# A change to a kernel

A Trainium2 kernel in Tile for eight cores. Each change is traced through the code before it is run; then its result is given, and at the end why.

## The inputs

From the reference program:

~~~python
kernel_name = 'mk_adaln_d1_jaxref_r8_0d9c51'
~~~

The reference program's inputs, by name, type and shape, before any split over the cores:

~~~text
L0_attn_x: bfloat16 [2, 1024, 256]
L0_attn_Wq: bfloat16 [256, 256]
L0_attn_bq: bfloat16 [256]
L0_attn_Wk: bfloat16 [256, 256]
L0_attn_bk: bfloat16 [256]
L0_attn_Wv: bfloat16 [256, 256]
L0_attn_bv: bfloat16 [256]
L0_attn_Wo: bfloat16 [256, 256]
L0_attn_bo: bfloat16 [256]
L0_ffn_gate_w: bfloat16 [32, 256]
L0_ffn_w1: bfloat16 [32, 256, 176]
L0_ffn_w2: bfloat16 [32, 176, 256]
L0_ffn_w3: bfloat16 [32, 256, 176]
L0_ffn_sw1: bfloat16 [256, 352]
L0_ffn_sw2: bfloat16 [352, 256]
L0_ffn_sw3: bfloat16 [256, 352]
L0_c: bfloat16 [2, 256]
L0_wmod: bfloat16 [256, 1536]
~~~

## The kernel

This version passes the check below. Lines that stand in the diff are not repeated here, as marked.

~~~python
import numpy as np
import concourse.bass as bass
import concourse.tile as tile
from concourse import mybir
import ml_dtypes
BF = mybir.dt.bfloat16
F32 = mybir.dt.float32
ACTF = mybir.ActivationFunctionType
ALU = mybir.AluOpType
AX = mybir.AxisListType
GROUPS = [list(range(8))]
NE = 32
NI = 176
CAP = 256.0
TINY = float(np.finfo(np.float32).tiny)
def input_shard_spec():
    ax = ("core_a", "core_b", "hbm")
    return {
        "L0_attn_Wq": (None, ax),
        "L0_attn_Wk": (None, ax),
        "L0_attn_Wv": (None, ax),
        "L0_attn_bq": (ax,),
        "L0_attn_bk": (ax,),
    }
def _tables():
    bf = ml_dtypes.bfloat16
    ratio = np.float32(2.0 ** (-8.0 / 16))
    slopes = (ratio ** np.arange(1, 17, dtype=np.float32)).astype(np.float32)
    dist = np.arange(1 - 1024, 1, dtype=np.float32)
    auxr = np.zeros((8, 7, 1024), np.float32)
    for g in range(8):
        auxr[g, 0] = 1.0
        for h in range(2):
            v = (np.float32(4.0) * slopes[2 * g + h] * dist).astype(np.float32)
            hi = v.astype(bf).astype(np.float32)
            r = v - hi
            mid = r.astype(bf).astype(np.float32)
            lo = r - mid
            auxr[g, 1 + 3 * h] = hi
            auxr[g, 2 + 3 * h] = mid
            auxr[g, 3 + 3 * h] = lo
    auxl = np.zeros((7, 128), np.float32)
    for h in range(2):
        q0, k0 = 32 * h, 64 + 32 * h
        auxl[0, q0 + 16:q0 + 19] = 1.0
        auxl[0, k0 + 19:k0 + 22] = 1.0
        auxl[1 + 3 * h, q0 + 19] = -1.0
        for i in range(3):
            auxl[1 + 3 * h + i, k0 + 16 + i] = 1.0
    cw = np.zeros((8, 2, 16), np.float32)
    for p in range(8):
        cw[p, 0, 0:8] = np.arange(8) < p
        cw[p, 1, 0:8] = 1.0
        cw[p, 1, 8:16] = np.arange(8) < p
    ident = np.eye(128, dtype=np.float32)
    neg = -30000.0
    mkk = np.tril(np.full((128, 128), neg, np.float32), -1)
    tri = np.triu(np.ones((128, 128), np.float32), 1)
    ones = np.ones((128, 128), np.float32)
    sel = np.zeros((128, 128), np.float32)
    for h in range(2):
        sel[32 * h:32 * h + 16, h] = 1.0
        sel[64 + 32 * h:64 + 32 * h + 16, 2 + h] = 1.0
    mats = np.stack([ident, mkk, ones, tri, sel, mkk.T], axis=1)
    cw = np.ascontiguousarray(np.broadcast_to(cw[:, None], (8, 128, 2, 16)))
    return auxr.astype(bf), auxl.astype(bf), cw, mats.astype(bf)
def kernel(tc, ins, outs):
    nc = tc.nc
    x = ins["L0_attn_x"]
    out = outs[0]
    auxr_np, auxl_np, cw_np, mats_np = _tables()
    auxr_d = nc.inline_tensor(auxr_np, name="auxrtab")
    auxl_d = nc.inline_tensor(auxl_np, name="auxltab")
    cw_d = nc.inline_tensor(cw_np, name="cwtab")
    negi_d = nc.inline_tensor(np.ascontiguousarray(np.broadcast_to(-np.arange(1, 33, dtype=np.float32), (128, 32))), name="negitab")
    mats_d = nc.inline_tensor(mats_np, name="matstab")
    from contextlib import ExitStack
    with ExitStack() as st:
        sb = st.enter_context(tc.sbuf_pool(name="sb", bufs=1))
# ... lines 80 to 88 stand in the diff
                inc = cc.remote_dma_broadcast_einops(dst, src, remote_sem=r, **kw)
                cc.wait_inc(r, inc, acquire=[dst])
        pid = nc.sync.partition_id()
        xo = sb.tile([128, 2, 256], BF, name="xo")
        nc.sync.dma_start(out=xo[:], in_=x[:, bass.ds(pid * 128, 128), :].rearrange("b p d -> p b d"))
        c2 = sb.tile([2, 256], BF, name="c2")
        nc.scalar.dma_start(out=c2[:], in_=ins["L0_c"][:, :])
        mats = sb.tile([128, 6, 128], BF, name="mats")
        nc.scalar.dma_start(out=mats[:], in_=mats_d[:, :, :])
        ident, mkk, ones, tri, sel, mkq = [mats[:, i, :] for i in range(6)]
        wmod = sb.tile([128, 2, 1536], BF, name="wmod")
        wmsrc = ins["L0_wmod"].rearrange("(j p) m -> p j m", p=128)
        nc.scalar.dma_start(out=wmod[:, :, 0:512], in_=wmsrc[:, :, 0:512])
        auxr = sb.tile([7, 1024], BF, name="auxr")
        nc.sync.dma_start(out=auxr[:], in_=auxr_d[bass.ds(pid, 1), :, :].rearrange("g p t -> p (g t)"))
        auxl = sb.tile([7, 128], BF, name="auxl")
        nc.scalar.dma_start(out=auxl[:], in_=auxl_d[:, :])
        brow = sb.tile([1, 2, 32], BF, name="brow")
        wqkv = sb.tile([128, 3, 2, 32], BF, name="wqkv")
        for i, n in enumerate(["Wq", "Wk", "Wv"]):
# ... lines 109 to 115 stand in the diff
        nc.sync.dma_start(out=bvc[:], in_=ins["L0_attn_bv"].rearrange("(j p) -> p j", p=128))
        bor = sb.tile([1, 256], BF, name="bor")
        nc.sync.dma_start(out=bor[:], in_=ins["L0_attn_bo"].rearrange("(o m) -> o m", o=1))
        gw = sb.tile([32, 256], BF, name="gw")
        nc.sync.dma_start(out=gw[:], in_=ins["L0_ffn_gate_w"][:, :])
        cwt = sb.tile([128, 2, 16], F32, name="cwt")
        nc.sync.dma_start(out=cwt[:], in_=cw_d[bass.ds(pid, 1), :, :, :].rearrange("g p a k -> p (g a) k"))
        negi = sb.tile([128, 32], F32, name="negi")
        nc.sync.dma_start(out=negi[:], in_=negi_d[:, :])
        w13 = sb.tile([128, 2, 32, 352], BF, name="w13")
        w2s = sb.tile([128, 47, 256], BF, name="w2s")
        sw13 = sb.tile([128, 2, 2, 352], BF, name="sw13")
        w2flat = ins["L0_ffn_w2"].rearrange("e i d -> (e i) d")
        def load_w13(e0):
            return [nc.sync.dma_start(
                out=w13[:, wi, e0:e0 + 8, :],
                in_=ins["L0_ffn_" + n][e0:e0 + 8].rearrange("e (p j) i -> p e (j i)", j=2))
                for wi, n in enumerate(["w1", "w3"])]
        def load_w2(c0):
            return [nc.sync.dma_start(out=w2s[:, c0:c0 + 11, :],
                                      in_=w2flat[c0 * 128:(c0 + 11) * 128, :].rearrange("(c p) d -> p c d", p=128))]
        for wi, n in enumerate(["sw1", "sw3"]):
            nc.sync.dma_start(out=sw13[:, wi], in_=ins["L0_ffn_" + n].rearrange("(p j) i -> p j i", j=2))
        nc.sync.dma_start(out=w2s[:, 44:46, :], in_=ins["L0_ffn_sw2"][0:256, :].rearrange("(c p) d -> p c d", p=128))
        nc.sync.dma_start(out=w2s[0:96, 46, :], in_=ins["L0_ffn_sw2"][256:352, :])
        mrk = sb.tile([1, 4], BF, name="mrk")
        def gated(slot, src, loads):
            m = nc.gpsimd.tensor_copy(out=mrk[:, slot:slot + 1], in_=src)
# ... lines 144 to 166 stand in the diff
        scT = sb.tile([128, 2, 2], BF, name="scT")
        nc.vector.tensor_copy(out=scT[:], in_=ptp[:, 0:8].rearrange("p (j k) -> p j k", j=2)[:, :, 0:2])
        pm1 = sm("pm1")
# ... lines 170 to 207 stand in the diff
                in_=wqkv[:, i].rearrange("p j (h r) -> p j h r", h=2))
# ... lines 209 to 289 stand in the diff
            for h in range(2):
                for qi in range(8):
                    sp = big("sp")
                    n = (qi + 1) * 128
                    for c0 in range(0, n, 512):
                        w = min(512, n - c0)
                        nc.tensor.matmul(sp[:, c0:c0 + w], lhsT=qT[b][:, qi * 128:(qi + 1) * 128], rhs=kT[b][:, h, c0:c0 + w], start=True, stop=True)
                    nc.vector.tensor_tensor(out=sp[:, n - 128:n], in0=sp[:, n - 128:n], in1=mkq, op=ALU.add)
                    mf = wk.tile([128, 1], F32, name="mf")
                    nc.vector.tensor_reduce(out=mf[:], in_=sp[:, 0:n], axis=AX.X, op=ALU.max)
                    c = 32 * h + 20
# ... lines 301 to 312 stand in the diff
                    k0 = ki * 128
                    for c0 in range(k0 // 512 * 512, 1024, 512):
# ... lines 315 to 321 stand in the diff
                        nc.tensor.matmul(pcs[c0 // 512][32 * h:32 * h + 17, c1 - c0:512], lhsT=vau[b][:, ki, h, :], rhs=p[:, c1:c0 + 512], start=ki == 0, stop=ki == 4 * (c0 // 512) + 3)
            cx = wk.tile([64, 1024], BF, name="cx", bufs=1)
# ... lines 324 to 331 stand in the diff
                    nc.tensor.transpose(pcxv[:, t, 32 * h:32 * h + 17], cx[hs, t * 128:(t + 1) * 128], ident[hs, hs])
            for h in range(2):
                rlf = wk.tile([128, 8], F32, name="rl")
                nc.vector.reciprocal(out=rlf[:], in_=pcxv[:, :, 32 * h + 16])
# ... lines 336 to 418 stand in the diff
            mk = sb.tile([128, 32], BF, name="mk%d" % b)
            m8 = sb.tile([128, 8], F32, name="m8%d" % b)
# ... lines 421 to 458 stand in the diff
                    for j in range(2):
                        if gi == 16:
                            rhs = sw13[:, wi, j, :]
                        else:
                            rhs = w13[:, wi, 2 * gi:2 * gi + 2, j * NI:(j + 1) * NI]
# ... lines 464 to 469 stand in the diff
                    for k in range(2):
                        e = 2 * gi + k
                        nc.vector.scalar_tensor_tensor(out=hw[:, e * NI:(e + 1) * NI], in0=hh[:, 512 + k * NI:512 + (k + 1) * NI],
                                                       scalar=wg[b][:, e:e + 1], in1=s[:, k * NI:(k + 1) * NI], op0=ALU.mult, op1=ALU.mult)
            def tr(chunks):
                ptm = sm("ptm", BF)
# ... lines 476 to 515 stand in the diff
            nc.vector.tensor_tensor(out=ob[:], in0=yo[:], in1=x1[:, b, :], op=ALU.add)
            coll(every[:, b], ob[:], repeat="R p f -> S p R f")
# ... lines 518 to 527 stand in the diff
~~~

## The check

Each version is built for the chip and then run in the instruction-level simulator with its race detector on. The run must end, and the outputs must be finite and agree with the reference within bounds. A version can fail by a data race, a semaphore race, a deadlock, NaN or inf, wrong values, a read of memory that it has not written, or a refusal by the build. The simulator fills memory that was never written with NaN and refuses most reads of bytes that still belong to an earlier tile. Tile gives a tile its slot at its first write; tiles of one tag take their slots in the order in which the code first writes them, while other ready work may be reordered; a deadlock over slots is found when the kernel is built.

## Change 1, to the kernel above

~~~diff
--- before.py
+++ after.py
@@ -80,9 +80,9 @@
         wk = st.enter_context(tc.sbuf_pool(name="wk", bufs=2))
         ps = st.enter_context(tc.psum_pool(name="ps", bufs=1))
         def big(name):
-            return ps.tile([128, 1024], F32, name=name, tag="big", bufs=2)
+            return ps.tile([128, 1024], F32, name=name, tag="big", bufs=3)
         def sm(name, dt=F32):
-            return ps.tile([128, 512 if dt == F32 else 1024], dt, name=name, tag="sm", bufs=4)
+            return ps.tile([128, 512 if dt == F32 else 1024], dt, name=name, tag="sm", bufs=2)
         def coll(dst, src, **kw):
             with tc.collective(replica_groups=GROUPS, shared_outs=[dst], sems=1) as cc:
                 (r,) = cc.sems
@@ -109,7 +109,8 @@
             nc.sync.dma_start(out=wqkv[:, i], in_=ins["L0_attn_" + n].rearrange("(j p) m -> p j m", p=128))
         for i, n in enumerate(["bq", "bk"]):
             nc.sync.dma_start(out=brow[:, i, :], in_=ins["L0_attn_" + n].rearrange("(o m) -> o m", o=1))
-        nc.scalar.dma_start(out=wmod[:, :, 512:1536], in_=wmsrc[:, :, 512:1536])
+        def wload2():
+            nc.scalar.dma_start(out=wmod[:, :, 512:1536], in_=wmsrc[:, :, 512:1536])
         wo = sb.tile([128, 2, 256], BF, name="wo")
         nc.sync.dma_start(out=wo[:], in_=ins["L0_attn_Wo"].rearrange("(j p) m -> p j m", p=128))
         bvc = sb.tile([128, 2], BF, name="bvc")
@@ -144,23 +145,68 @@
             for fn, i in loads:
                 for d in fn(i):
                     tc.add_manual_dep(d.ins, m.ins.name, mybir.DependencyInfo(mybir.DependencyClass.Sync, mybir.DependencyReason.DATA), reason="weights behind the exchange")
+        done = {}
+        heap = []
+        def start(t, gen):
+            heap.append([t, len(heap), gen])
+        def run():
+            waiting = []
+            now = 0.0
+            while heap or waiting:
+                assert heap, [w[0] for w in waiting]
+                heap.sort(key=lambda e: (e[0], e[1]))
+                t, i, gen = heap.pop(0)
+                now = max(now, t)
+                try:
+                    r = next(gen)
+                except StopIteration:
+                    r = None
+                if isinstance(r, str):
+                    if r in done:
+                        heap.append([now, i, gen])
+                    else:
+                        waiting.append((r, i, gen))
+                elif r is not None:
+                    heap.append([now + r, i, gen])
+                for w in [w for w in waiting if w[0] in done]:
+                    waiting.remove(w)
+                    heap.append([now, w[1], w[2]])
+        def half(name, dt=F32):
+            t = big(name)
+            return t[:, 0:512] if dt == F32 else t[:].bitcast(dt)[:, 0:1024]
+        junk = sb.tile([1, 8], F32, name="junk")
+        nc.vector.memset(junk[:], 0.0)
+        nc.scalar.activation(junk[:], junk[:], ACTF.Tanh)
+        wqp = sb.tile([128, 2, 128], BF, name="wqp")
+        nc.vector.memset(wqp[:], 0.0)
         mhalf = sb.tile([128, 8], F32, name="mhalf")
         nc.vector.memset(mhalf[:], -0.5)
-        wqp = sb.tile([128, 2, 128], BF, name="wqp")
-        nc.vector.memset(wqp[:], 0.0)
+        euler = sb.tile([128, 32], F32, name="euler")
+        nc.vector.memset(euler[:], float(np.e))
         vau, kz = [], []
         for b in range(2):
-            z = sb.tile([128, 2, 1024], BF, name="kz%d" % b)
-            nc.gpsimd.memset(z[:], 0.0)
-            kz.append(z)
             v = sb.tile([128, 8, 2, 17], BF, name="vau%d" % b)
-            nc.gpsimd.memset(v[:], 1.0)
+            nc.vector.memset(v[:], 1.0)
             vau.append(v)
+            kz.append(sb.tile([128, 2, 1024], BF, name="kz%d" % b))
+        nc.gpsimd.memset(kz[0][:], 0.0)
+        wload2()
         th = sb.tile([2, 256], F32, name="th")
         nc.scalar.activation(th[:], c2[:], ACTF.Tanh, scale=0.5)
         sc = sb.tile([2, 256], BF, name="sc")
         nc.vector.scalar_tensor_tensor(out=th[:], in0=th[:], scalar=1.0, in1=c2[:], op0=ALU.add, op1=ALU.mult)
         nc.vector.tensor_scalar_mul(out=sc[:], in0=th[:], scalar1=0.5)
+        def rstd(dst, var):
+            nc.vector.tensor_scalar_add(out=dst, in0=var, scalar1=1e-5)
+            nc.gpsimd.tensor_tensor(out=dst, in0=dst, in1=mhalf[:, 0:dst.shape[1]], op=ALU.pow)
+        stt = sb.tile([128, 2, 6], F32, name="stt")
+        mv = sb.tile([128, 2, 2], F32, name="mv")
+        rs = sb.tile([128, 2], F32, name="rs")
+        for b in range(2):
+            nc.vector.bn_stats(out=stt[:, b, :], in_=xo[:, b, :])
+        for b in range(2):
+            nc.vector.bn_aggr(out=mv[:, b, :], in_=stt[:, b, :])
+        rstd(rs[:], mv[:, :, 1])
         ptp = sm("ptp", BF)
         for j in range(2):
             nc.tensor.transpose(ptp[:, 4 * j:4 * j + 2], sc[:, j * 128:(j + 1) * 128], ident[0:2, 0:2])
@@ -170,38 +216,33 @@
         for k in range(4):
             for j in range(2):
                 nc.tensor.matmul(pm1[:, 2 * k:2 * k + 2], lhsT=wmod[:, j, k * 128:(k + 1) * 128], rhs=scT[:, j, :], start=j == 0, stop=j == 1)
+        xn = sb.tile([128, 2, 256], BF, name="xn")
+        for b in range(2):
+            nc.vector.tensor_scalar(out=xn[:, b, :], in0=xo[:, b, :], scalar1=mv[:, b, 0:1], scalar2=rs[:, b:b + 1], op0=ALU.subtract, op1=ALU.mult)
         sac = sb.tile([128, 2, 2], F32, name="sac")
         cac = sb.tile([128, 2, 2], F32, name="cac")
         pm1v = pm1[:, 0:8].rearrange("p (k j r) -> p k j r", k=2, j=2)
         nc.vector.tensor_copy(out=sac[:], in_=pm1v[:, 0])
         nc.vector.tensor_scalar_add(out=cac[:], in0=pm1v[:, 1], scalar1=1.0)
-        def layernorm(src, dst, nt, tag):
-            stt = sb.tile([128, nt, 6], F32, name="stt" + tag)
-            mv = sb.tile([128, nt, 2], F32, name="mv" + tag)
-            rs = sb.tile([128, nt], F32, name="rs" + tag)
-            for t in range(nt):
-                nc.vector.bn_stats(out=stt[:, t, :], in_=src(t))
-                nc.vector.bn_aggr(out=mv[:, t, :], in_=stt[:, t, :])
-            nc.vector.tensor_scalar_add(out=rs[:], in0=mv[:, :, 1], scalar1=1e-5)
-            nc.gpsimd.tensor_tensor(out=rs[:], in0=rs[:], in1=mhalf[:, 0:nt], op=ALU.pow)
-            for t in range(nt):
-                nc.vector.tensor_scalar(out=dst(t), in0=src(t), scalar1=mv[:, t, 0:1], scalar2=rs[:, t:t + 1], op0=ALU.subtract, op1=ALU.mult)
         hTall = []
         for b in range(2):
-            xn = sb.tile([128, 256], BF, name="xn%d" % b)
-            layernorm(lambda t: xo[:, b, :], lambda t: xn[:], 1, "a%d" % b)
-            pt = sm("pt", BF)
+            pt = half("pt", BF)
             hTo = sb.tile([128, 2, 128], BF, name="hTo%d" % b)
             for j in range(2):
-                nc.tensor.transpose(pt[:, j * 128:(j + 1) * 128], xn[:, j * 128:(j + 1) * 128], ident)
-            nc.vector.tensor_scalar(out=hTo[:, 0, :], in0=pt[:, 0:128], scalar1=cac[:, 0, b:b + 1], scalar2=sac[:, 0, b:b + 1], op0=ALU.mult, op1=ALU.add)
-            nc.scalar.activation(hTo[:, 1, :], pt[:, 128:256], ACTF.Identity, scale=cac[:, 1, b:b + 1], bias=sac[:, 1, b:b + 1])
+                nc.tensor.transpose(pt[:, j * 128:(j + 1) * 128], xn[:, b, j * 128:(j + 1) * 128], ident)
+            for j in range(2):
+                if (j + b) % 2 == 0:
+                    nc.vector.tensor_scalar(out=hTo[:, j, :], in0=pt[:, j * 128:(j + 1) * 128], scalar1=cac[:, j, b:b + 1], scalar2=sac[:, j, b:b + 1], op0=ALU.mult, op1=ALU.add)
+                else:
+                    nc.scalar.activation(hTo[:, j, :], pt[:, j * 128:(j + 1) * 128], ACTF.Identity, scale=cac[:, j, b:b + 1], bias=sac[:, j, b:b + 1])
             ha = sb.tile([128, 8, 256], BF, name="hTall%d" % b)
+            hTall.append((ha, hTo))
+        def gather_h(b):
+            ha, hTo = hTall[b]
             coll(ha[:], hTo[:].rearrange("p j t -> p (j t)"), repeat="R p f -> S p R f")
-            hTall.append(ha)
-        pw = ps.tile([128, 512], F32, name="pw", tag="sm", bufs=4)
-        for i in range(14):
-            nc.tensor.matmul(pw[:], lhsT=ident, rhs=mats[:, 0:4, :], start=True, stop=True)
+        gather_h(0)
+        nc.gpsimd.memset(kz[1][:], 0.0)
+        gather_h(1)
         for i in range(2):
             nc.vector.tensor_copy(
                 out=wqp[:, :, 64 * i:64 * i + 64].rearrange("p j (h r) -> p j h r", h=2)[:, :, :, 0:16],
@@ -209,81 +250,96 @@
             nc.vector.tensor_copy(
                 out=auxl[0:1, 64 * i:64 * i + 64].rearrange("p (h r) -> p h r", h=2)[:, :, 0:16],
                 in_=brow[:, i, :].rearrange("p (h r) -> p h r", h=2))
-        gated(0, hTall[1][0:1, 0, 0:1], [(load_w13, 0), (load_w13, 8)])
-        qT, kT = [], []
+        pw = big("pw")
+        for i in range(8):
+            nc.tensor.matmul(pw[:, 0:512], lhsT=ident, rhs=mats[:, 0:4, :], start=True, stop=True)
+        scB = sb.tile([128, 2, 2, 128], BF, name="scB")
+        gab = sb.tile([128, 2, 2, 256], F32, name="gab")
+        sbc = sb.tile([128, 2, 2], F32, name="sbc")
+        cbc = sb.tile([128, 2, 2], F32, name="cbc")
+        gT = sb.tile([128, 2, 32], BF, name="gT")
+        bop = sb.tile([1, 256], BF, name="bop")
+        gs = sb.tile([128, 2, 256], F32, name="gs")
+        g2 = sb.tile([128, 2, 256], F32, name="g2")
+        for j in range(2):
+            nc.vector.tensor_copy(out=scB[:, j], in_=scT[:, j, :].unsqueeze(2).to_broadcast([128, 2, 128]))
+        def gains(gi, off):
+            pg = half("pg")
+            for b in range(2):
+                for j in range(2):
+                    nc.tensor.matmul(pg[:, b * 256:(b + 1) * 256], lhsT=scB[:, j, b], rhs=wmod[:, j, off:off + 256], start=j == 0, stop=j == 1)
+            pgv = pg.rearrange("p (b d) -> p b d", b=2)
+            nc.vector.tensor_scalar_mul(out=g2[:], in0=pgv, scalar1=2.0)
+            nc.vector.tensor_scalar(out=gs[:], in0=g2[:], scalar1=0.0, scalar2=-0.5, op0=ALU.is_ge, op1=ALU.add)
+            nc.vector.scalar_tensor_tensor(out=g2[:], in0=g2[:], scalar=-1.0, in1=g2[:], op0=ALU.mult, op1=ALU.max)
+            nc.vector.scalar_tensor_tensor(out=gab[:, gi], in0=g2[:], scalar=0.5, in1=gs[:], op0=ALU.max, op1=ALU.mult)
+        def mod2():
+            gains(0, 512)
+            yield 1.5
+            pm2 = half("pm2")
+            for k, off in enumerate([768, 1024]):
+                for jd in range(2):
+                    for j in range(2):
+                        nc.tensor.matmul(pm2[:, (2 * k + jd) * 2:(2 * k + jd) * 2 + 2],
+                                         lhsT=wmod[:, j, off:off + 256].rearrange("p (q j) -> p j q", j=2)[:, jd, :],
+                                         rhs=scT[:, j, :], start=j == 0, stop=j == 1)
+            pm2v = pm2[:, 0:8].rearrange("p (k j r) -> p k j r", k=2, j=2)
+            nc.vector.tensor_copy(out=sbc[:], in_=pm2v[:, 0])
+            nc.vector.tensor_scalar_add(out=cbc[:], in0=pm2v[:, 1], scalar1=1.0)
+            pgt = half("pgt", BF)
+            for j in range(2):
+                nc.tensor.transpose(pgt[:, j * 32:(j + 1) * 32], gw[:, :].rearrange("e (q j) -> e j q", j=2)[:, j, :], ident[0:32, 0:32])
+            nc.vector.tensor_copy(out=gT[:], in_=pgt[:, 0:64].rearrange("p (j e) -> p j e", j=2))
+            pbo = half("pbo")
+            for j in range(2):
+                nc.tensor.matmul(pbo[0:1, 0:256], lhsT=bvc[:, j:j + 1], rhs=wo[:, j, :], start=j == 0, stop=False)
+            nc.tensor.matmul(pbo[0:1, 0:256], lhsT=ones[0:1, 0:1], rhs=bor[:, :], start=False, stop=True)
+            nc.vector.tensor_copy(out=bop[:], in_=pbo[0:1, 0:256])
+            yield 1.0
+        def mod3():
+            gains(1, 1280)
+            yield 1.0
+        ENG = [mybir.EngineType.PE, mybir.EngineType.Activation, mybir.EngineType.DVE]
+        qT = [sb.tile([128, 1024], BF, name="qk%d" % b) for b in range(2)]
+        kT = kz
         sq = [sb.tile([128, 1024], BF, name="sq%d" % b) for b in range(2)]
-        for b in range(2):
-            q = sb.tile([128, 1024], BF, name="qk%d" % b)
-            k = kz[b]
+        oks = [sb.tile([1, 1], mybir.dt.int32, name="ok%d" % b) for b in range(2)]
+        def qkv(b):
+            ha = hTall[b][0]
             for hf in range(2):
                 cs = slice(hf * 512, hf * 512 + 512)
-                pqk = sm("pqk")
-                nc.tensor.matmul(pqk[:], lhsT=auxl[:, :], rhs=auxr[:, cs], start=True, stop=False)
+                pqk = half("pqk")
+                nc.tensor.matmul(pqk, lhsT=auxl[:, :], rhs=auxr[:, cs], start=True, stop=False)
                 for j in range(2):
-                    nc.tensor.matmul(pqk[:].rearrange("p (r t) -> p r t", r=4), lhsT=wqp[:, j, :],
-                                     rhs=hTall[b][:, 4 * hf:4 * hf + 4, j * 128:(j + 1) * 128], start=False, stop=j == 1)
-                nc.vector.tensor_copy(out=q[:, cs], in_=pqk[:])
-                nc.scalar.activation(sq[b][:, cs], pqk[:], ACTF.Square)
-                nc.scalar.copy(k[0:32, 0, cs], pqk[64:96, :])
-                nc.vector.tensor_copy(out=k[32:64, 1, cs], in_=pqk[96:128, :])
-            pv = sm("pv")
+                    nc.tensor.matmul(pqk.rearrange("p (r t) -> p r t", r=4), lhsT=wqp[:, j, :],
+                                     rhs=ha[:, 4 * hf:4 * hf + 4, j * 128:(j + 1) * 128], start=False, stop=j == 1)
+                nc.vector.tensor_copy(out=qT[b][:, cs], in_=pqk)
+                nc.scalar.copy(kT[b][0:32, 0, cs], pqk[64:96, :])
+                nc.vector.tensor_copy(out=kT[b][32:64, 1, cs], in_=pqk[96:128, :])
+                yield 0.7
+            pv = half("pv")
             for t in range(8):
                 for j in range(2):
-                    nc.tensor.matmul(pv[:, t * 32:(t + 1) * 32], lhsT=hTall[b][:, t, j * 128:(j + 1) * 128], rhs=wqkv[:, 2, j], start=j == 0, stop=j == 1)
+                    nc.tensor.matmul(pv[:, t * 32:(t + 1) * 32], lhsT=ha[:, t, j * 128:(j + 1) * 128], rhs=wqkv[:, 2, j], start=j == 0, stop=j == 1)
             nc.vector.tensor_copy(out=vau[b][:, :, :, 0:16], in_=pv[:, 0:256].rearrange("p (t h r) -> p t h r", t=8, h=2))
-            qT.append(q)
-            kT.append(k)
-        ENG = [mybir.EngineType.PE, mybir.EngineType.Activation, mybir.EngineType.DVE]
+            done["qkv%d" % b] = 1
         def scores_ok(b):
-            pn = sm("pn")
+            yield "qkv%d" % b
+            nc.vector.tensor_tensor(out=sq[b][:], in0=qT[b][:], in1=qT[b][:], op=ALU.mult)
+            yield 0.8
+            pn = half("pn")
             for t in range(8):
                 nc.tensor.matmul(pn[:, t * 4:t * 4 + 4], lhsT=sq[b][:, t * 128:(t + 1) * 128], rhs=sel[:, 0:4], start=True, stop=True)
             mx = sb.tile([128, 2], BF, name="mx%d" % b)
             nc.vector.tensor_reduce(out=mx[:], in_=pn[:, 0:32].rearrange("p (t w h) -> p w t h", w=2, h=2), axis=AX.XY, op=ALU.max)
+            yield 0.8
             for w in range(2):
                 nc.tensor.matmul(pn[0:1, 128 + w * 128:256 + w * 128], lhsT=mx[:, w:w + 1], rhs=ident, start=True, stop=True)
             m1 = sb.tile([1, 2], F32, name="m1%d" % b)
             nc.vector.tensor_reduce(out=m1[:], in_=pn[0:1, 128:384].rearrange("p (w t) -> p w t", w=2), axis=AX.X, op=ALU.max)
-            ok = sb.tile([1, 1], mybir.dt.int32, name="ok%d" % b)
             nc.vector.scalar_tensor_tensor(out=m1[:, 0:1], in0=m1[:, 0:1], scalar=1.0, in1=m1[:, 1:2], op0=ALU.mult, op1=ALU.mult)
-            nc.vector.tensor_scalar(out=ok[:], in0=m1[:, 0:1], scalar1=57600.0, scalar2=None, op0=ALU.is_le)
-            return ok
-        def attend(b, q, ctx):
-            pT = {}
-            pctx, pcv = {}, {}
-            for h in range(2):
-                pctx[h] = sm("pctx")
-                pcv[h] = pctx[h][:, 0:136].rearrange("p (t r) -> p t r", t=8)
-            combos = [[(0, 0)], [(0, 1), (0, 7)], [(0, 2), (0, 6)], [(0, 3), (0, 5)], [(0, 4), (1, 4)],
-                      [(1, 0)], [(1, 1), (1, 7)], [(1, 2), (1, 6)], [(1, 3), (1, 5)]]
-            for ci, combo in enumerate(combos):
-                sp = big("sp")
-                p = wk.tile([128, 1024], BF, name="pT%d" % ci, tag="pT%d" % ci, bufs=1)
-                off = 0
-                for h, ki in combo:
-                    n = 1024 - ki * 128
-                    pT[(h, ki)] = p[:, off:off + n]
-                    c0 = 0
-                    while c0 < n:
-                        w = min(n - c0, 512 - (off + c0) % 512)
-                        first = c0 == 0
-                        nc.tensor.matmul(sp[:, off + c0:off + c0 + w], lhsT=kT[b][:, h, ki * 128:(ki + 1) * 128],
-                                         rhs=q[:, ki * 128 + c0:ki * 128 + c0 + w], start=True, stop=not first)
-                        if first:
-                            nc.tensor.matmul(sp[:, off:off + 128], lhsT=ident, rhs=mkk, start=False, stop=True)
-                        c0 += w
-                    off += n
-                nc.scalar.activation(p[:, 0:off], sp[:, 0:off], ACTF.Exp, scale=0.25)
-                if ci in (4, 8):
-                    h = 0 if ci == 4 else 1
-                    for qi in range(8):
-                        for kk in range(qi + 1):
-                            nc.tensor.matmul(pcv[h][:, qi, :], lhsT=pT[(h, kk)][:, (qi - kk) * 128:(qi - kk + 1) * 128],
-                                             rhs=vau[b][:, kk, h, :], start=kk == 0, stop=kk == qi)
-                    rl = wk.tile([128, 8], F32, name="rl")
-                    nc.vector.reciprocal(out=rl[:], in_=pcv[h][:, :, 16])
-                    nc.vector.tensor_tensor(out=ctx[:, :, 16 * h:16 * h + 16], in0=pcv[h][:, :, 0:16],
-                                            in1=rl[:].unsqueeze(2).to_broadcast([128, 8, 16]), op=ALU.mult)
+            nc.vector.tensor_scalar(out=oks[b][:], in0=m1[:, 0:1], scalar1=57600.0, scalar2=None, op0=ALU.is_le)
+            done["ok%d" % b] = 1
         def attend_true_max(b, ctx):
             mcol = wk.tile([128, 8, 128], BF, name="mcol", bufs=1)
             nc.vector.memset(mcol[:], 0.0)
@@ -301,12 +357,13 @@
                     nc.vector.tensor_copy(out=mcol[:, qi, c:c + 1], in_=mf[:])
                     nc.vector.tensor_tensor(out=mcol[:, qi, c + 1:c + 2], in0=mf[:], in1=mcol[:, qi, c:c + 1], op=ALU.subtract)
             for hf in range(2):
-                pmx = sm("pmx")
+                pmx = half("pmx")
                 for t in range(4):
                     nc.tensor.matmul(pmx[:, t * 128:(t + 1) * 128], lhsT=mcol[:, 4 * hf + t, :], rhs=ident, start=True, stop=True)
                 hs = slice(hf * 512, hf * 512 + 512)
-                nc.vector.tensor_tensor(out=qT[b][:, hs], in0=qT[b][:, hs], in1=pmx[:], op=ALU.subtract)
-            pcs = [sm("pcs") for _ in range(2)]
+                nc.vector.tensor_tensor(out=qT[b][:, hs], in0=qT[b][:, hs], in1=pmx, op=ALU.subtract)
+            pcb = big("pcb")
+            pcs = [pcb[:, 0:512], pcb[:, 512:1024]]
             for h in range(2):
                 for ki in range(8):
                     sp = big("sp")
@@ -315,7 +372,7 @@
                         c1 = max(c0, k0)
                         nc.tensor.matmul(sp[:, c1:c0 + 512], lhsT=kT[b][:, h, k0:k0 + 128], rhs=qT[b][:, c1:c0 + 512], start=True, stop=True)
                     nc.vector.tensor_tensor(out=sp[:, k0:k0 + 128], in0=sp[:, k0:k0 + 128], in1=mkk, op=ALU.add)
-                    p = wk.tile([128, 1024], BF, name="pTs", tag="pT%d" % (ki % 2), bufs=1)
+                    p = wk.tile([128, 1024], BF, name="pTs", tag="pT%d" % (7 + ki % 2), bufs=1)
                     nc.scalar.activation(p[:, k0:1024], sp[:, k0:1024], ACTF.Exp, scale=0.25)
                     for c0 in range(k0 // 512 * 512, 1024, 512):
                         c1 = max(c0, k0)
@@ -324,8 +381,8 @@
             for h in range(2):
                 for c in range(2):
                     nc.vector.tensor_copy(out=cx[32 * h:32 * h + 17, c * 512:c * 512 + 512], in_=pcs[c][32 * h:32 * h + 17, :])
-            pcx = sm("pcx", BF)
-            pcxv = pcx[:].rearrange("p (t r) -> p t r", t=8)
+            pcx = half("pcx", BF)
+            pcxv = pcx[:, 0:512].rearrange("p (t r) -> p t r", t=8)
             for t in range(8):
                 for h in range(2):
                     hs = slice(32 * h, 32 * h + 17)
@@ -336,83 +393,107 @@
                 nc.vector.tensor_tensor(out=ctx[:, :, 16 * h:16 * h + 16], in0=pcxv[:, :, 32 * h:32 * h + 16],
                                         in1=rlf[:].unsqueeze(2).to_broadcast([128, 8, 16]), op=ALU.mult)
         ctxs = [sb.tile([128, 8, 32], BF, name="ctx%d" % b) for b in range(2)]
-        def attention(b):
-            with tc.high_priority():
-                ok = scores_ok(b)
-            attend(b, qT[b], ctxs[b])
-            okr = nc.values_load(ok[0:1, 0:1], engines=ENG)
+        COMBOS = [[(0, 0)], [(0, 1), (0, 7)], [(0, 2), (0, 6)], [(0, 3), (0, 5)], [(0, 4), (1, 4)],
+                  [(1, 0)], [(1, 1), (1, 7)], [(1, 2), (1, 6)], [(1, 3), (1, 5)]]
+        def attend(b):
+            q, ctx = qT[b], ctxs[b]
+            yield "qkv%d" % b
+            if b:
+                yield "exp0"
+            pT = {}
+            pctx = sm("pctx")
+            pcv = [pctx[:, 136 * h:136 * h + 136].rearrange("p (t r) -> p t r", t=8) for h in range(2)]
+            def scores(ci):
+                sp = big("sp")
+                off = 0
+                for h, ki in COMBOS[ci]:
+                    n = 1024 - ki * 128
+                    c0 = 0
+                    while c0 < n:
+                        w = min(n - c0, 512 - (off + c0) % 512)
+                        first = c0 == 0
+                        nc.tensor.matmul(sp[:, off + c0:off + c0 + w], lhsT=kT[b][:, h, ki * 128:(ki + 1) * 128],
+                                         rhs=q[:, ki * 128 + c0:ki * 128 + c0 + w], start=True, stop=not first)
+                        if first:
+                            nc.tensor.matmul(sp[:, off:off + 128], lhsT=ident, rhs=mkk, start=False, stop=True)
+                        c0 += w
+                    off += n
+                p = wk.tile([128, 1024], BF, name="pT%d" % ci, tag="pT%d" % ci, bufs=1)
+                nc.scalar.activation(p[:, 0:off], sp[:, 0:off], ACTF.Exp, scale=0.25)
+                off = 0
+                for h, ki in COMBOS[ci]:
+                    pT[(h, ki)] = p[:, off:off + 1024 - ki * 128]
+                    off += 1024 - ki * 128
+            def values(h, q0, q1):
+                for qi in range(q0, q1):
+                    for kk in range(qi + 1):
+                        nc.tensor.matmul(pcv[h][:, qi, :], lhsT=pT[(h, kk)][:, (qi - kk) * 128:(qi - kk + 1) * 128],
+                                         rhs=vau[b][:, kk, h, :], start=kk == 0, stop=kk == qi)
+                if q1 == 8:
+                    rl = wk.tile([128, 8], F32, name="rl")
+                    nc.vector.reciprocal(out=rl[:], in_=pcv[h][:, :, 16])
+                    nc.vector.tensor_tensor(out=ctx[:, :, 16 * h:16 * h + 16], in0=pcv[h][:, :, 0:16],
+                                            in1=rl[:].unsqueeze(2).to_broadcast([128, 8, 16]), op=ALU.mult)
+            for ci in range(9):
+                scores(ci)
+                yield 0.95
+                if ci == 6:
+                    values(0, 0, 5)
+                elif ci == 7:
+                    values(0, 5, 8)
+            done["exp%d" % b] = 1
+            yield 0.5 if b else 1.2
+            values(1, 0, 5)
+            yield 0.3
+            values(1, 5, 8)
+            yield "ok%d" % b
+            yield 0.3
+            okr = nc.values_load(oks[b][0:1, 0:1], engines=ENG)
             with tc.If(okr < 1):
                 attend_true_max(b, ctxs[b])
-        scB = sb.tile([128, 2, 2, 128], BF, name="scB")
-        gab = sb.tile([128, 2, 2, 256], F32, name="gab")
-        sbc = sb.tile([128, 2, 2], F32, name="sbc")
-        cbc = sb.tile([128, 2, 2], F32, name="cbc")
-        gT = sb.tile([128, 2, 32], BF, name="gT")
-        bop = sb.tile([1, 256], BF, name="bop")
-        def mod2():
-            for j in range(2):
-                nc.vector.tensor_copy(out=scB[:, j], in_=scT[:, j, :].unsqueeze(2).to_broadcast([128, 2, 128]))
-            gs = sb.tile([128, 2, 256], F32, name="gs")
-            g2 = sb.tile([128, 2, 256], F32, name="g2")
-            for gi, off in enumerate([512, 1280]):
-                pg = sm("pg")
-                for b in range(2):
-                    for j in range(2):
-                        nc.tensor.matmul(pg[:, b * 256:(b + 1) * 256], lhsT=scB[:, j, b], rhs=wmod[:, j, off:off + 256], start=j == 0, stop=j == 1)
-                pgv = pg[:].rearrange("p (b d) -> p b d", b=2)
-                nc.vector.tensor_scalar_mul(out=g2[:], in0=pgv, scalar1=2.0)
-                nc.vector.tensor_scalar(out=gs[:], in0=g2[:], scalar1=0.0, scalar2=-0.5, op0=ALU.is_ge, op1=ALU.add)
-                nc.vector.scalar_tensor_tensor(out=g2[:], in0=g2[:], scalar=-1.0, in1=g2[:], op0=ALU.mult, op1=ALU.max)
-                nc.vector.scalar_tensor_tensor(out=gab[:, gi], in0=g2[:], scalar=0.5, in1=gs[:], op0=ALU.max, op1=ALU.mult)
-            pm2 = sm("pm2")
-            for k, off in enumerate([768, 1024]):
-                for jd in range(2):
-                    for j in range(2):
-                        nc.tensor.matmul(pm2[:, (2 * k + jd) * 2:(2 * k + jd) * 2 + 2],
-                                         lhsT=wmod[:, j, off:off + 256].rearrange("p (q j) -> p j q", j=2)[:, jd, :],
-                                         rhs=scT[:, j, :], start=j == 0, stop=j == 1)
-            pm2v = pm2[:, 0:8].rearrange("p (k j r) -> p k j r", k=2, j=2)
-            nc.vector.tensor_copy(out=sbc[:], in_=pm2v[:, 0])
-            nc.vector.tensor_scalar_add(out=cbc[:], in0=pm2v[:, 1], scalar1=1.0)
-            pgt = sm("pgt", BF)
-            for j in range(2):
-                nc.tensor.transpose(pgt[:, j * 32:(j + 1) * 32], gw[:, :].rearrange("e (q j) -> e j q", j=2)[:, j, :], ident[0:32, 0:32])
-            nc.vector.tensor_copy(out=gT[:], in_=pgt[:, 0:64].rearrange("p (j e) -> p j e", j=2))
-            pbo = sm("pbo")
-            for j in range(2):
-                nc.tensor.matmul(pbo[0:1, 0:256], lhsT=bvc[:, j:j + 1], rhs=wo[:, j, :], start=j == 0, stop=False)
-            nc.tensor.matmul(pbo[0:1, 0:256], lhsT=ones[0:1, 0:1], rhs=bor[:, :], start=False, stop=True)
-            nc.vector.tensor_copy(out=bop[:], in_=pbo[0:1, 0:256])
+            done["ctx%d" % b] = 1
         x1 = sb.tile([128, 2, 256], F32, name="x1")
         h2T = [sb.tile([128, 2, 128], BF, name="h2T%d" % b) for b in range(2)]
         wg = [sb.tile([128, 32], F32, name="wg%d" % b) for b in range(2)]
         cna = [sb.tile([128, 8, 32], BF, name="cna%d" % b) for b in range(2)]
         def mid(b):
+            yield "ctx%d" % b
             cr = sb.tile([128, 8, 32], BF, name="cr%d" % b)
             coll(cr[:], ctxs[b][:], rearrange="R p S f -> S p R f")
             if b == 0:
                 gated(1, cr[0:1, 0, 0:1], [(load_w2, 0), (load_w2, 11), (load_w13, 16)])
+            yield 2.0
             cT = sb.tile([128, 256], BF, name="cT%d" % b)
-            pct = sm("pct", BF)
+            pct = half("pct", BF)
             for j in range(2):
                 nc.tensor.transpose(pct[:, j * 128:(j + 1) * 128], cr[:, 4 * j:4 * j + 4, :].rearrange("p r f -> p (r f)"), ident)
             nc.vector.tensor_copy(out=cT[:], in_=pct[:, 0:256])
-            po = sm("po")
+            yield 0.7
+            po = half("po")
             nc.tensor.matmul(po[:, 0:256], lhsT=ones[0:1, :], rhs=bop[:, :], start=True, stop=False)
             for j in range(2):
                 nc.tensor.matmul(po[:, 0:256], lhsT=cT[:, j * 128:(j + 1) * 128], rhs=wo[:, j, :], start=False, stop=j == 1)
             xx = x1[:, b, :]
             nc.vector.tensor_tensor(out=xx, in0=po[:, 0:256], in1=gab[:, 0, b, :], op=ALU.mult)
             nc.vector.tensor_tensor(out=xx, in0=xx, in1=xo[:, b, :], op=ALU.add)
+            stt = sb.tile([128, 6], F32, name="sttb%d" % b)
+            mv = sb.tile([128, 2], F32, name="mvb%d" % b)
+            rs = sb.tile([128, 1], F32, name="rsb%d" % b)
+            nc.vector.bn_stats(out=stt[:], in_=xx)
+            nc.vector.bn_aggr(out=mv[:], in_=stt[:])
+            rstd(rs[:], mv[:, 1:2])
             xn2 = sb.tile([128, 2, 128], BF, name="xn2%d" % b)
-            layernorm(lambda t: xx, lambda t: xn2[:].rearrange("p j q -> p q j"), 1, "b%d" % b)
-            pt2 = sm("pt2", BF)
+            nc.vector.tensor_scalar(out=xn2[:].rearrange("p j q -> p q j"), in0=xx, scalar1=mv[:, 0:1], scalar2=rs[:], op0=ALU.subtract, op1=ALU.mult)
+            yield 2.7
+            pt2 = half("pt2", BF)
             for j in range(2):
                 nc.tensor.transpose(pt2[:, j * 128:(j + 1) * 128], xn2[:, j, :], ident)
             for j in range(2):
                 nc.vector.tensor_scalar(out=h2T[b][:, j, :], in0=pt2[:, j * 128:(j + 1) * 128],
                                         scalar1=cbc[:, j, b:b + 1], scalar2=sbc[:, j, b:b + 1], op0=ALU.mult, op1=ALU.add)
-            plg = sm("plg")
+            done["h2T%d" % b] = 1
+            yield 0.9
+            plg = half("plg")
             for j in range(2):
                 nc.tensor.matmul(plg[:, 0:32], lhsT=h2T[b][:, j, :], rhs=gT[:, j, :], start=j == 0, stop=j == 1)
             ew = sb.tile([128, 32], F32, name="ew%d" % b)
@@ -421,38 +502,48 @@
             nm = sb.tile([128, 1], F32, name="nm%d" % b)
             ssum = sb.tile([128, 1], F32, name="ssum%d" % b)
             key = sb.tile([128, 32], F32, name="key%d" % b)
-            nc.vector.tensor_reduce(out=nm[:], in_=plg[:, 0:32], axis=AX.X, op=ALU.max, negate=True)
-            nc.scalar.activation(ew[:], plg[:, 0:32], ACTF.Exp, bias=nm[:], accum_out=ssum[:])
+            nc.vector.tensor_reduce(out=nm[:], in_=plg[:, 0:32], axis=AX.X, op=ALU.max)
+            nc.vector.tensor_scalar(out=ew[:], in0=plg[:, 0:32], scalar1=nm[:], scalar2=None, op0=ALU.subtract)
+            nc.gpsimd.tensor_tensor(out=ew[:], in0=euler[:], in1=ew[:], op=ALU.pow)
+            nc.vector.tensor_reduce(out=ssum[:], in_=ew[:], axis=AX.X, op=ALU.add)
             nc.vector.reciprocal(out=ssum[:], in_=ssum[:])
             nc.vector.tensor_scalar(out=ew[:], in0=ew[:], scalar1=ssum[:], scalar2=None, op0=ALU.mult)
             nc.vector.scalar_tensor_tensor(out=key[:], in0=ew[:], scalar=TINY, in1=negi[:], op0=ALU.is_lt, op1=ALU.mult)
             nc.vector.tensor_tensor(out=key[:], in0=key[:], in1=ew[:], op=ALU.add)
             nc.vector.max(out=m8[:], in_=key[:])
             nc.vector.tensor_scalar(out=mk[:], in0=key[:], scalar1=m8[:, 5:6], scalar2=None, op0=ALU.is_ge)
-            pcn = sm("pcn")
+            yield 2.2
+            pcn = half("pcn")
             nc.tensor.matmul(pcn[:, 0:32], lhsT=ones, rhs=mk[:], start=True, stop=True)
+            nc.tensor.matmul(pcn[:, 32:64], lhsT=tri, rhs=mk[:], start=True, stop=True)
             cnt = sb.tile([128, 32], BF, name="cnt%d" % b)
+            bas = sb.tile([128, 32], F32, name="bas%d" % b)
+            bas2 = sb.tile([128, 32], F32, name="basl%d" % b)
             nc.vector.tensor_copy(out=cnt[:], in_=pcn[:, 0:32])
-            nc.tensor.matmul(pcn[:, 32:64], lhsT=tri, rhs=mk[:], start=True, stop=True)
+            nc.vector.tensor_copy(out=bas2[:], in_=pcn[:, 32:64])
             coll(cna[b][:], cnt[:], repeat="R p f -> S p R f")
             if b == 0:
                 gated(2, cna[b][0:1, 0, 0:1], [(load_w13, 24), (load_w2, 22), (load_w2, 33)])
             nc.vector.tensor_tensor(out=wg[b][:], in0=ew[:], in1=mk[:], op=ALU.mult)
-            bas = sb.tile([128, 32], F32, name="bas%d" % b)
+            yield 1.8
             tmpc = sb.tile([128, 32, 8 + 8 * b], F32, name="tmpc%d" % b)
             for bb in range(b + 1):
                 nc.vector.tensor_tensor(out=tmpc[:, :, 8 * bb:8 * bb + 8], in0=cna[bb][:].rearrange("p r e -> p e r"),
                                         in1=cwt[:, b, 8 * bb:8 * bb + 8].unsqueeze(1).to_broadcast([128, 32, 8]), op=ALU.mult)
             nc.vector.tensor_reduce(out=bas[:], in_=tmpc[:], axis=AX.X, op=ALU.add)
-            nc.vector.tensor_tensor(out=bas[:], in0=pcn[:, 32:64], in1=bas[:], op=ALU.add)
+            nc.vector.tensor_tensor(out=bas[:], in0=bas2[:], in1=bas[:], op=ALU.add)
             nc.vector.scalar_tensor_tensor(out=wg[b][:], in0=bas[:], scalar=CAP, in1=wg[b][:], op0=ALU.is_lt, op1=ALU.mult)
+            done["wg%d" % b] = 1
         every = sb.tile([128, 2, 8, 256], BF, name="every")
         def experts(b):
-            y = sm("y")
+            yield "h2T%d" % b
+            if b:
+                yield "moe0"
             hw = wk.tile([128, 34 * NI], BF, name="hw")
-            order = [16] + list(range(16))
-            ndone = 0
+            y = None
             hts = {}
+            st8 = {"n": 0}
+            slots = {}
             def l1(gi):
                 hh = big("hh")
                 for wi in range(2):
@@ -464,6 +555,9 @@
                         nc.tensor.matmul(hh[:, wi * 512:wi * 512 + 352], lhsT=h2T[b][:, j, :], rhs=rhs, start=j == 0, stop=j == 1)
                 s = wk.tile([128, 352], BF, name="silu", bufs=3)
                 nc.scalar.activation(s[:], hh[:, 0:352], ACTF.Silu)
+                slots[gi] = (hh, s)
+            def gate(gi):
+                hh, s = slots.pop(gi)
                 if gi == 16:
                     nc.vector.tensor_tensor(out=hw[:, 32 * NI:34 * NI], in0=hh[:, 512:864], in1=s[:], op=ALU.mult)
                 else:
@@ -476,40 +570,55 @@
                 hTm = wk.tile([128, 4, 128], BF, name="hTm", bufs=6)
                 for i, c in enumerate(chunks):
                     hts[c] = hTm[:, i, :]
-                for i, c in enumerate(chunks):
                     w = min(128, 34 * NI - c * 128)
                     nc.tensor.transpose(ptm[0:w, i * 128:(i + 1) * 128], hw[:, c * 128:c * 128 + w], ident)
-                w = min(128, 34 * NI - chunks[-1] * 128)
-                if w < 128:
-                    for i, c in enumerate(chunks):
-                        ww = min(128, 34 * NI - c * 128)
-                        nc.scalar.copy(hTm[0:ww, i, :], ptm[0:ww, i * 128:(i + 1) * 128])
+                if min(128, 34 * NI - chunks[-1] * 128) < 128:
+                    n = len(chunks) - 1
+                    nc.scalar.copy(hTm[:, 0:n, :], ptm[:, 0:n * 128].rearrange("p (c t) -> p c t", t=128))
+                    nc.scalar.copy(hTm[0:96, n, :], ptm[0:96, n * 128:(n + 1) * 128])
                 else:
                     nc.scalar.copy(hTm[:, 0:len(chunks), :], ptm[:, 0:len(chunks) * 128].rearrange("p (c t) -> p c t", t=128))
-            state = {"n": 0}
             def l2(chunks):
                 for c in chunks:
                     w = min(128, 34 * NI - c * 128)
-                    nc.tensor.matmul(y[:, 0:256], lhsT=hts[c][0:w, :], rhs=w2s[0:w, c, :], start=state["n"] == 0, stop=state["n"] == 46)
-                    state["n"] += 1
+                    nc.tensor.matmul(y[:, 0:256], lhsT=hts[c][0:w, :], rhs=w2s[0:w, c, :], start=st8["n"] == 0, stop=st8["n"] == 46)
+                    st8["n"] += 1
             l1(16)
+            gate(16)
+            yield 0.6
             l1(0)
-            tr([44, 45, 46])
-            pend = [[44, 45, 46]]
+            yield 0.6
+            l1(1)
+            yield "wg%d" % b
+            y = sm("y")
+            gate(0)
+            pend = []
             avail = 0
-            for gi in range(1, 17):
+            for gi in range(2, 19):
                 if gi < 16:
                     l1(gi)
-                while (avail + 4) * 128 <= gi * 2 * NI:
-                    ch = list(range(avail, avail + 4))
+                if gi - 1 < 16:
+                    gate(gi - 1)
+                if gi == 2:
+                    tr([44, 45, 46])
+                    pend.append([44, 45, 46])
+                ready = min(gi - 1, 16)
+                new = []
+                while (avail + 4) * 128 <= ready * 2 * NI:
+                    new.append(list(range(avail, avail + 4)))
+                    avail += 4
+                for ch in new:
                     tr(ch)
-                    pend.append(ch)
-                    avail += 4
-                    if len(pend) > 1:
-                        l2(pend.pop(0))
+                if pend:
+                    l2(pend.pop(0))
+                pend += new
+                if gi == 15:
+                    done["moe%d" % b] = 1
+                yield 1.05
             while pend:
                 l2(pend.pop(0))
-            assert avail == 44, avail
+            assert avail == 44 and st8["n"] == 47, (avail, st8)
+            yield 0.3
             yo = wk.tile([128, 256], F32, name="yo")
             ob = wk.tile([128, 256], BF, name="ob")
             nc.vector.tensor_tensor(out=yo[:], in0=y[:, 0:256], in1=gab[:, 1, b, :], op=ALU.mult)
@@ -518,10 +627,21 @@
             ov = out[b].rearrange("(r p) d -> p r d", p=128)
             nc.sync.dma_start(out=ov[:, 0:4], in_=every[:, b, 0:4, :])
             nc.scalar.dma_start(out=ov[:, 4:8], in_=every[:, b, 4:8, :])
-        mod2()
-        attention(0)
-        mid(0)
-        attention(1)
-        mid(1)
-        experts(0)
-        experts(1)
+        def w_first():
+            gated(0, hTall[1][0][0:1, 0, 0:1], [(load_w13, 0), (load_w13, 8)])
+            yield 0.1
+        with tc.manual_schedule():
+            start(18.0, mod2())
+            start(20.0, qkv(0))
+            start(22.0, w_first())
+            start(22.5, scores_ok(0))
+            start(23.9, qkv(1))
+            start(21.5, attend(0))
+            start(25.5, scores_ok(1))
+            start(25.0, attend(1))
+            start(28.0, mod3())
+            start(30.0, mid(0))
+            start(30.0, mid(1))
+            start(30.0, experts(0))
+            start(30.0, experts(1))
+            run()
~~~

### Trace

**1. The diff, hunk by hunk.**
- Pools: PSUM tag "big" goes from 2 to 3 buffers, tag "sm" from 4 to 2.
- The second `wmod` load moves into `wload2`, called later on the scalar queue.
- New Python event loop (`start`, `run`, `heap`, `done`) and `half`, which takes half of a "big" tile. New `junk` and `euler`; `vau` memset on vector; `kz` memsets split around the gathers.
- The first layer norm is inlined: `stt`, `mv`, `rs`, `xn`.
- `attend_true_max`: `pmx` and `pcx` become halves of "big"; `pcs` becomes two halves of one "big" tile `pcb`; the `pTs` tag changes to pT7/pT8.
- `attend`, `mid` and `experts` become generators; the router exponential becomes a gpsimd `pow`; `hh` is read by a later `gate`.
- The main order is produced by `run()` inside `tc.manual_schedule()`.

**2. PSUM space.** A "big" tile is 1024×4 = 4096 bytes, two banks; three take 12 KiB. An "sm" tile is 2 KiB; two take 4 KiB. The sum is 16384 bytes, exactly the eight banks. `half(…, BF)` bitcasts to 2048 columns and keeps 1024, which is 2 KiB or one bank. The space fits.

**3. Moved and new names.** `wload2()` issues before `gains` and `pm2`, the only readers of columns 512 and up; `pm1` reads 0 to 511. `euler` and `mhalf` are memset before their `pow`. `kz[1]` is memset before `qkv(1)`. `bas2` is copied from `pcn[:, 32:64]` before its read. `rstd` takes SBUF operands only, so gpsimd stays off PSUM, and `ew` is moved out of `plg` by vector before its `pow`. These close.

**4. The event loop, by hand.** The code order depends on the times.
- 18.0 `mod2`, 19.5 its second part. `qkv(0)` at 20.0, 20.7, 21.4, setting `qkv0`.
- `attend(0)` at 21.5: `scores(0)`, then one every 0.95: `scores(7)` at 28.15, `scores(8)` at 29.1. At 30.05 it sets `exp0`; 31.25 and 31.55 give `values(1, …)`; `ok0` was set at 24.1; at 31.85 the If of b=0, then `ctx0`.
- `qkv(1)` runs 23.9 to 25.3. `attend(1)` waits for `exp0`, so `scores(0)` comes at 30.05, `scores(8)` at 37.65, `exp1` at 38.6, `values` at 39.1 and 39.4. `ok1` was set at 27.1, so the If of b=1 comes at 39.7.
- `mid(0)` resumes at 31.85; `pct` 33.85, `po` 34.55, `pt2` and `h2T0` 37.25, `plg` 38.15, `pcn` 40.35, `wg0` 42.15.
- `experts(0)` resumes at 37.25: `l1(16)`, `gate(16)`; `l1(0)` at 37.85; `l1(1)` at 38.45; then `yield "wg%d" % b` parks it until 42.15.

**5. pT slots across batches.** Could `attend(1)` write a pT buffer that batch 0 still has to read? pT4 is rewritten at 33.85, after the last batch 0 reads at 31.55. The If of b=0 at 31.85 uses pT7 and pT8, which batch 1 first writes at 36.7. No slot is missing.

**6. The "sm" slots.** `pctx` of b=1 is live from 30.05 to 39.4. `y` and the loop's `ptm` tiles of `experts(0)` are first written after 42.15, so `y` plus one `ptm` fit in two slots; `ptm` in the first trip precedes `y`. The removed fourth buffer costs nothing here.

**7. The "big" slots around 39.7.** Is a slot free for everything the If of b=1 writes? At 38.45 the tiles `hh` of gi=0 and gi=1 are written. Their reads are `nc.scalar.activation(s[:], hh[:, 0:352], ACTF.Silu)` in `l1`, and `in0=hh[:, 512 + k * NI:512 + (k + 1) * NI]` in `gate`. `gate(0)` follows the `wg0` park at 42.15, and `gate(1)` follows that. So from 38.45 to 42.15 two of three slots stay held; one remains. `plg` at 38.15 is released after its vector reads.

**8. The If body of b=1 with one free slot.** `with tc.If(okr < 1): attend_true_max(b, ctxs[b])` is emitted whether or not the branch is taken at run time.
- First loop, 16 trips: each `sp` is written, masked, reduced and released. One slot suffices.
- `pmx`, two trips: written, subtracted, released. One suffices.
- Second loop, h=0, ki=0: `sp` is written, masked, read by Exp, released. Then `nc.tensor.matmul(pcs[c0 // 512][…])` first writes `pcb`, taking that slot. `pcb` is read only by the `cx` copies after both h passes and all eight ki.
- ki=1: `sp = big("sp")` and its first matmul need a slot. Held: `hh` 0, `hh` 1, `pcb`. All three are taken.

**9. Can any of the three be freed?** `pcb` needs all remaining ki, hence this `sp`. The `hh` tiles need `gate(0)` and `gate(1)`. `gate(0)` reads `wg[0]`, which needs `mk`, the counts in `pcn` and the gather of `cna[0]`. `pcn` is a "big" half first written at 40.35, later in code order than the If's `sp` tiles, so it cannot receive a slot ahead of them. Moving `gate(0)` ahead of the If is therefore closed as well: its input sits behind the same tag. Instructions of an If are also not interleaved with those outside. The cycle is `sp` → `hh` release → `gate` → `wg[0]` → `pcn` → `sp`.

**10. The If of b=0 for contrast.** At 31.85 no `hh` exists, and the batch 1 `sp` tiles are released by their Exp within the same step. `pcb` and `sp` find three slots. Only the second If is short.

**11. Weighing.** Space, operand engines and first writes close. The slot cycle of steps 7 to 9 follows from fixed Python times and does not depend on data or run time, so it is met on any schedule that keeps tag order. The forecast is a deadlock over the "big" slots, found while the kernel is being built.

Verdict before the run: it deadlocks (chance of passing: 6 in 100).

### Result

The version deadlocked.

~~~text
concourse.bass_interp.DeadlockException: Deadlock detected!
Tile sp_1062 (needed by I-1059, BassTileConditionalBlock from kernel.py::452) is waiting for a slot of tag 'big' of pool 'ps' (bufs=3); only 2 of that tag's slots are held (by hh_1008, hh_982), but this control-flow block can't start until as many are free as its body uses.
If the tiles on a line above must be live at the same time, raise bufs= for their tag or give some of them another tag.
Core 0, ins I-1338, InstRemoteDMABroadcastHostgenTriggerAnt from kernel.py::89 deadlocked waiting for instruction I-1334, InstTensorTensor from kernel.py::393 to complete in instruction I-1338
Core 0, ins I-1338, InstRemoteDMABroadcastHostgenTriggerAnt from kernel.py::89 deadlocked waiting for instruction I-1331, InstTensorTensor from kernel.py::393 to complete in instruction I-1338
Core 0, ins I-1339, InstRemoteWaitInc from kernel.py::90 deadlocked waiting for instruction I-1338, InstRemoteDMABroadcastHostgenTriggerAnt from kernel.py::89 to complete in instruction I-1339
Core 0, ins I-1341, InstMatmult from kernel.py::517 deadlocked waiting for instruction I-1059, BassTileConditionalBlock from kernel.py::452 to start in instruction I-1341
Core 0, ins I-1341, InstMatmult from kernel.py::517 deadlocked waiting for instruction I-1313, InstMatmult from kernel.py::389 to start in instruction I-1341
Core 0, ins I-1342, InstMatmult from kernel.py::518 deadlocked waiting for instruction I-1341, InstMatmult from kernel.py::517 to start in instruction I-1342
Core 0, ins I-1342, InstMatmult from kernel.py::518 deadlocked waiting for instruction I-1313, InstMatmult from kernel.py::389 to start in instruction I-1342
Core 0, ins I-1346, InstTensorCopy from kernel.py::522 deadlocked waiting for instruction I-1341, InstMatmult from kernel.py::517 to complete in instruction I-1346
[cut]
~~~

## Trying a fix

Steps 7 to 9 found it: `sp_1062` of block I-1059 lacks a "big" slot beside `hh_1008` and `hh_982`, bufs=3. Batch 0's gated `hh` tiles must follow `ctx1`. Step 6 missed a twin in "sm": `y` of batch 1, written at 57.0, starves batch 0's `ptm` at 57.9.

~~~diff
--- before.py
+++ after.py
@@ -587,8 +587,11 @@
             gate(16)
             yield 0.6
+            yield "ctx1"
             l1(0)
             yield 0.6
             l1(1)
             yield "wg%d" % b
+            if b:
+                yield "y0"
             y = sm("y")
             gate(0)
@@ -623,4 +626,5 @@
             ob = wk.tile([128, 256], BF, name="ob")
             nc.vector.tensor_tensor(out=yo[:], in0=y[:, 0:256], in1=gab[:, 1, b, :], op=ALU.mult)
+            done["y%d" % b] = 1
             nc.vector.tensor_tensor(out=ob[:], in0=yo[:], in1=x1[:, b, :], op=ALU.add)
             coll(every[:, b], ob[:], repeat="R p f -> S p R f")
~~~

No `hh` is held when the second If is emitted at 39.7, so all three "big" slots can serve it. Afterwards `hh` 0 and 1 hold two slots and `pcn`, then `pct`, pass through the third. Batch 1 writes its `y` only after batch 0's is read at 60.3, leaving one "sm" slot for `ptm`. Both new waits name events set earlier by independent generators. The remaining risk is a race or a wrong value elsewhere in a large change. Chance of passing: 80 in 100.

The patched version passed the check.

The patched version passed; it was not run on a chip. The patch cures the fault and gives up `l1(0)` and `l1(1)` of batch 0 ahead of the second If. "must follow `ctx1`" is stronger than the rule: an `hh` tile written before the If does no harm if its release does not wait on anything behind the If. Parking on `wg0` before `l1(0)` should also do, by the code; at these times it would write the tiles from 42.15 on, after the If as well. "events set earlier" is false: the waits park at 37.85 and 57.0, the events come at 39.7 and 60.3. No run tested the `y0` wait alone.

## Why change 1 failed

The deciding rule comes from the message: a control-flow block "can't start until as many are free as its body uses". Here the body needs at least two "big" slots, since `pcb` stays live across every later `sp` of its second loop. The kernel before the change wrote all attention before `experts(0)`, and kept `pcs` and `pmx` in "sm".

On a chip. The build stops while the instructions are being ordered, so no program exists and nothing reaches a chip.

The trace in hindsight. Steps 7 and 9 decided it, and the message confirms the two `hh` holders and the `pcn` link.

Step 8, "ki=1: `sp = big("sp")` and its first matmul need a slot": the block never starts, because its slots are demanded beforehand. `pcb` is therefore never written, and two slots are held, not the three that steps 8 and 9 count.

Step 7, "At 38.45 the tiles `hh` of gi=0 and gi=1 are written": gi=0 is written at 37.85.

Step 6, "`pctx` of b=1 is live from 30.05 to 39.4": 30.05 is only its `tile()` call. Its first write, in `values(0, 0, 5)`, comes at 36.7, and it takes its slot then.

Step 6, "The removed fourth buffer costs nothing here": two buffers were removed, not one, and it ignores `experts(1)`. By the code, the `y` of batch 1 and the `y` of batch 0 would hold both "sm" slots when `experts(0)` needs `ptm` for chunks 40 to 43, and its own `y` is freed only after those chunks. No run showed this second deadlock. The patched version excludes it through `yield "y0"` and `done["y%d" % b] = 1`.

To carry over. When a change interleaves phases that share a pool tag, count the slots held at each If by tiles whose release waits on work behind that If, and set what is left against all the slots that its body uses, not only those live at the same time, since the block must have them before it starts. A tile that is released without the If only delays it. Run the count for every tag whose `bufs` or whose users changed, through every overlap of phases: "big" gained a buffer here and still ran short.
